# A change to a kernel

A Trainium2 kernel in raw Bass. Each change is traced through the code before it is run; then its result is given, and at the end why.

## The inputs

From the reference program:

~~~python
kernel_name = 'mk_adj_resnorm_d1_adj_r2_1f7e69'
_drawn_inputs = setup_inputs
def setup_inputs(seed: int=0):
    np.random.seed(seed)
    _w = jnp.asarray
    def _rec_inputs():
        import jax
        import jax.numpy as jnp
        _gk = jax.random.key(seed)
        x = -0.0001071 + 1.001 * jax.random.normal(jax.random.fold_in(_gk, 1), (8, 1500, 64), jnp.float32)
        _w = (1.0 + jnp.arange(1500, dtype=jnp.float32)) ** (-0.5)
        _w = _w / _w.mean()
        _pij = jnp.clip(0.0106667 * _w[:, None] * _w[None, :], 0.0, 1.0)
        _a = jax.random.uniform(jax.random.fold_in(_gk, 2), (8, 1500, 1500)) < _pij
        _af = _a.astype(jnp.float32)
        adj = _af
        return (x, adj)
    x, adj = _rec_inputs()
    def _L0_gnn_setup():
        import jax, jax.numpy as jnp
        import numpy as np
        B, N, F = (2, 1500, 64)
        H, OUT, ATT = (4, 16, 16)
        DENSITY = 0.01
        key = jax.random.key(seed)
        ks = jax.random.split(key, 6)
        h = jax.random.normal(ks[0], (B, N, F), dtype=jnp.float32)
        a = (jax.random.uniform(ks[1], (B, N, N)) < DENSITY).astype(jnp.float32)
        glorot = lambda k, shape: jax.random.uniform(k, shape, jnp.float32, -1.0, 1.0) * jnp.sqrt(6.0 / (shape[-2] + shape[-1]))
        kernel = glorot(ks[2], (H, F, OUT))
        attention_kernel = glorot(ks[3], (H, F, ATT))
        attention_kernel_2 = glorot(ks[4], (H, F, ATT))
        bias = jax.random.normal(ks[5], (1, 1, H, OUT), dtype=jnp.float32) * 0.01
        return {'h': h, 'a': a, 'kernel': kernel, 'attention_kernel': attention_kernel, 'attention_kernel_2': attention_kernel_2, 'bias': bias}
    _L0_gnn_all = _L0_gnn_setup()
    _L0_gnn_in = {k: v for k, v in _L0_gnn_all.items() if k in ('kernel', 'attention_kernel', 'attention_kernel_2', 'bias')}
    del _L0_gnn_all
    return {'x': x, 'adj': adj, 'L0_gnn_kernel': _L0_gnn_in['kernel'], 'L0_gnn_attention_kernel': _L0_gnn_in['attention_kernel'], 'L0_gnn_attention_kernel_2': _L0_gnn_in['attention_kernel_2'], 'L0_gnn_bias': _L0_gnn_in['bias']}
def setup_inputs(seed=0):
    import zlib
    import numpy as np
    out = dict(_drawn_inputs(seed))
    spreads = {}
    factors = {'L0_gnn_bias': 7.56}
    for name, (base, spread) in spreads.items():
        noise = np.random.default_rng([zlib.crc32(name.encode()), seed]).standard_normal(out[name].shape)
        drawn = base * np.exp(spread * noise) if base else spread * noise
        out[name] = jnp.asarray(drawn.astype(out[name].dtype))
    for name, factor in factors.items():
        out[name] = (out[name] * factor).astype(out[name].dtype)
    return out
~~~

## The kernel

This version passes the check below. Parts that the changes do not touch are left out, as marked.

~~~python
from contextlib import ExitStack
import concourse.bass as bass
from concourse import mybir
F32 = mybir.dt.float32
BF16 = mybir.dt.bfloat16
I32 = mybir.dt.int32
ALU = mybir.AluOpType
ACT = mybir.ActivationFunctionType
AX_X = mybir.AxisListType.X
P = 128
B, N, F, H, D = 8, 1500, 64, 4, 16
T = 125
NT = N // T
SJ = 4
# ... lines 15 to 22 stand in the diff
GAIN = 4.0
SCALE = 0.05
EPS = 1e-5
SELF_PART = (0, 0, 1, 1, 0, 2)
OTHER_PART = (0, 1, 0, 1, 2, 0)
# ... lines 28 to 34 stand in the diff
CONSTS = 13
STACK_DMAS = 2 * H * len(SELF_PART)
XT_ROUNDS = 2
# ... lines 38 to 47 stand in the diff
            return ctx.enter_context(nc.sbuf_tensor(name, shape, dt))
        def sem(name):
            return ctx.enter_context(nc.semaphore(name))
        w_proj = sb("w_proj", [F, 2 * HF], F32)
        w_val = sb("w_val", [F, HF], F32)
        bias_rep = sb("bias_rep", [P, HF], F32)
        ident = sb("ident", [P, P], F32)
        head_sum = sb("head_sum", [P, 2 * H], F32)
        x_sb = [sb(f"x_sb{p}", [P, NT, F], F32) for p in range(2)]
        xT = sb("xT", [F, N], F32)
        proj = sb("proj", [P, N], F32)
        rest = sb("rest", [P, N], F32)
        parts = [sb(f"part{k}", [P, N], BF16) for k in range(3)]
        self_st = [sb(f"self_st{p}", [KR, H, N], BF16) for p in range(2)]
        other_st = [sb(f"other_st{p}", [KR, H, NPAD], BF16) for p in range(2)]
        vals = [sb(f"vals{p}", [P, NT, H, OW], F32) for p in range(2)]
        stage = sb("stage", [P, SJ, N], F32)
        am1 = [sb(f"am1_{k}", [P, SJ, NPAD], BF16) for k in range(2)]
        shift = sb("shift", [P, H, NT, T], BF16)
        probs = sb("probs", [P, 3, H, W], F32)
        relu_dve = sb("relu_dve", [P, 2, W], F32)
# ... lines 69 to 72 left out
        yb = sb("yb", [P, SJ, HF], F32)
        sq = sb("sq", [P, SJ, HF], F32)
        mean = sb("mean", [P, SJ], F32)
        cent = [sb(f"cent{p}", [P, NT, HF], F32) for p in range(2)]
        var = sb("var", [P, NT], F32)
        rstd = sb("rstd", [P, NT], F32)
# ... lines 79 to 82 left out
        safe = [sb(f"safe{p}", [1, 1], I32) for p in range(2)]
# ... lines 84 to 88 left out
        numer = ctx.enter_context(nc.psum_tensor("numer", [P, 512], F32))
        misc = ctx.enter_context(nc.psum_tensor("misc", [P, 512], F32))
        weights_in = sem("weights_in")
        x_in = sem("x_in")
        stage_in = [sem(f"stage_in{j}") for j in range(SJ)]
        stage_free = sem("stage_free")
        consts = sem("consts")
        misc_full = sem("misc_full")
        misc_free = sem("misc_free")
        splits = sem("splits")
        stacks_in = sem("stacks_in")
        scored = sem("scored")
        half = sem("half")
        leaky_act = sem("leaky_act")
        leaky_dve = sem("leaky_dve")
        masked = sem("masked")
        expd = sem("expd")
        pv_done = sem("pv_done")
        numer_free = sem("numer_free")
        resid = sem("resid")
        squared = sem("squared")
        epi = sem("epi")
        mean_ready = sem("mean_ready")
        centered = sem("centered")
        newton = sem("newton")
        rstd_ready = sem("rstd_ready")
        normed = sem("normed")
# ... lines 116 to 119 left out
        safe_ready = sem("safe_ready")
        big_adj_in = sem("big_adj_in")
        big_scored = sem("big_scored")
        big_read = sem("big_read")
        big_max = sem("big_max")
        big_turned = sem("big_turned")
        big_parts = sem("big_parts")
        shift_in = sem("shift_in")
        shift_zeroed = sem("shift_zeroed")
# ... lines 129 to 137 stand in the diff
                sp.dma_start(x_sb[buf][0:T, :, :],
                             x[b, :, :].rearrange("(j p) f -> p j f", p=T)).then_inc(x_in, 16)
            def load_adj(b, tile, j):
# ... lines 141 to 148 stand in the diff
                                     parts[OTHER_PART[g]][HF + h * D:HF + (h + 1) * D, :]).then_inc(stacks_in, 16)
            sp.sem_inc(shift_zeroed, 16)
            sp.sem_inc(stored[0], 16)
            sp.sem_inc(stored[1], 16)
            load_x(0, 0)
            sp.dma_start(w_proj[:, 0:HF].rearrange("f (h d) -> f h d", h=H),
                         w_self.rearrange("h f d -> f h d")).then_inc(weights_in, 16)
            sp.dma_start(w_proj[:, HF:2 * HF].rearrange("f (h d) -> f h d", h=H),
                         w_other.rearrange("h f d -> f h d")).then_inc(weights_in, 16)
            sp.dma_start(w_val[:, :].rearrange("f (h d) -> f h d", h=H),
                         w_feat.rearrange("h f d -> f h d")).then_inc(weights_in, 16)
            sp.dma_start(bias_rep[:, :],
                         bias.rearrange("a b h d -> (a b) (h d)").broadcast_to([P, HF])).then_inc(weights_in, 16)
            for j in range(SJ):
                load_adj(0, j, j)
            sp.wait_ge(splits, SPLITS - 1)
            sp.wait_ge(consts, CONSTS)
# ... lines 166 to 212 stand in the diff
            pool.sem_inc(normed, 1)
            pool.memset(ident[:, :], 0.0).then_inc(consts, 1)
            pool.memset(head_sum[:, :], 1.0).then_inc(consts, 1)
            pool.memset(shift[:, :, :, :], 0.0).then_inc(consts, 1)
            for p in range(2):
                pool.memset(vals[p][:, :, :, :], 0.0).then_inc(consts, 1)
                pool.memset(other_st[p][:, :, N:NPAD], 0.0).then_inc(consts, 1)
# ... lines 220 to 223 left out
            pool.affine_select(out=head_sum[:, :], in_=head_sum[:, :], compare_op=ALU.is_ge, fill=0.0, base=0,
                               pattern=[[-D, 2 * H]], channel_multiplier=1).then_inc(consts, 1)
# ... lines 226 to 239 left out
            def convert(buf, j):
                pool.sem_inc(gate, 1)
                pool.tensor_scalar(am1[buf][0:T, j, 0:N], stage[0:T, j, :], -1.0, 1.0,
                                   ALU.add, ALU.mult).then_inc(stage_free, 1)
            def split(done):
                pool.sem_inc(gate, 1)
                pool.tensor_scalar(parts[0][:, :], proj[:, :], 1.0, 0.0, ALU.mult, ALU.add).then_inc(splits, 1)
                pool.wait_ge(splits, done + 1)
                pool.tensor_tensor(rest[:, :], proj[:, :], parts[0][:, :], ALU.subtract).then_inc(splits, 1)
                pool.wait_ge(splits, done + 2)
                pool.sem_inc(gate, 1)
                pool.tensor_scalar(parts[1][:, :], rest[:, :], 1.0, 0.0, ALU.mult, ALU.add).then_inc(splits, 1)
                pool.wait_ge(splits, done + 3)
                pool.tensor_tensor(rest[:, :], rest[:, :], parts[1][:, :], ALU.subtract).then_inc(splits, 1)
                pool.wait_ge(splits, done + 4)
                pool.sem_inc(gate, 1)
# ... lines 256 to 294 stand in the diff
            pe.wait_ge(consts, CONSTS)
            pe.wait_ge(weights_in, 64)
            def xT_round(buf, r, n):
                pe.wait_ge(misc_free, n)
                for k in range(3):
                    j = 6 * r + 2 * k
                    m = nc.tensor.transpose(misc[:, k * T:(k + 1) * T],
                                            x_sb[buf][0:T, j:j + 2, :].rearrange("p j f -> p (j f)"),
                                            ident[0:T, 0:T])
                m.then_inc(misc_full, 1)
            def proj_round(r, n):
                pe.wait_ge(misc_free, n)
# ... lines 307 to 324 left out
            def prep_round(buf, r, n, split_done):
                if r < XT_ROUNDS:
                    xT_round(buf, r, n)
                elif r < PROJ_ROUNDS:
                    proj_round(r - XT_ROUNDS, n)
                elif r < VALS_ROUNDS:
                    vals_round(r - PROJ_ROUNDS, n)
                else:
                    norms_round(r - VALS_ROUNDS, n, split_done)
            def out_round(n):
                pe.wait_ge(misc_free, n)
                for j in range(SJ):
                    m = nc.tensor.transpose(misc[0:T, j * P:(j + 1) * P], o_sb[:, j * T:(j + 1) * T], ident[:, :])
                m.then_inc(misc_full, 1)
# ... lines 339 to 454 stand in the diff
            dve.sem_inc(big_read, 1)
            dve.sem_inc(misc_free, 1)
            dve.sem_inc(numer_free, 1)
            dve.sem_inc(pv_done, 3)
            def take(buf, r, n, flags):
                dve.wait_ge(misc_full, n)
                if r < XT_ROUNDS:
# ... lines 462 to 465 left out
                    m.then_inc(misc_free, 1)
# ... lines 467 to 475 left out
                elif r == VALS_ROUNDS:
                    nc.vector.reduce_max(norm[0:T, 0:2 * H],
                                         misc[0:T, 0:NT * 2 * H].rearrange("p (c k) -> p k c", k=2 * H),
                                         axis=AX_X).then_inc(misc_free, 1)
                elif r == VALS_ROUNDS + 1:
                    nc.vector.reduce_max(norm_t[0:2 * H, 0:1], misc[0:2 * H, 0:P], axis=AX_X).then_inc(misc_free, 1)
                else:
                    nc.vector.reduce_max(flag_f[0:1, 0:1], misc[0:1, 0:H], axis=AX_X).then_inc(flag, 1)
                    nc.vector.reduce_max(flag_f[0:1, 1:2], misc[0:1, H:2 * H], axis=AX_X).then_inc(misc_free, 1)
                    dve.wait_ge(misc_free, n + 1)
                    dve.wait_ge(flag, flags + 1)
                    nc.vector.tensor_tensor(flag_f[0:1, 2:3], flag_f[0:1, 0:1], flag_f[0:1, 1:2],
                                            ALU.mult).then_inc(flag, 1)
                    dve.wait_ge(flag, flags + 2)
                    nc.vector.tensor_scalar(flag_f[0:1, 3:4], flag_f[0:1, 2:3], 1.0 / 16, SAFE * SAFE,
# ... lines 491 to 549 stand in the diff
                                            ALU.mult).then_inc(misc_free, 1)
                elif step == 4:
                    dve.wait_ge(misc_free, misc_n + 1)
                    nc.vector.tensor_tensor(ob[0:T, :, :], ob[0:T, :, :],
# ... lines 554 to 632 stand in the diff
    import concourse.bacc as _bacc
    from concourse import mybir as _mybir
    from concourse.bass_utils import run_bass_kernel_spmd as _run
    nc = _bacc.Bacc("TRN2", target_bir_lowering=False, num_devices=1)
    arrays, args = {}, []
# ... lines 638 to 641 left out
    out = nc.dram_tensor("out", (B, N, F), F32, kind="ExternalOutput").ap()
# ... lines 643 to 645 left out
~~~

## The check

Each version is built for the chip and then run in the instruction-level simulator with its race detector on. The run must end, and the outputs must be finite and agree with the reference within bounds. A version can fail by a data race, a semaphore race, a deadlock, NaN or inf, wrong values, a read of memory that it has not written, or a refusal by the build. The simulator fills memory that was never written with NaN and refuses most reads of bytes that still belong to an earlier tile.

## Change 1, to the kernel above

~~~diff
--- before.py
+++ after.py
@@ -15,8 +15,10 @@
 W = SJ * T
 NS = NT // SJ
 NPAD = 1536
-PAIRS = 2 * NT
-QB = NS * PAIRS
+UNITS = H * NT
+UB = NS * UNITS
+BANKS = 6
+LEAD = 4
 HF = H * D
 OW = 32
 BIG = 2.0 ** 100
@@ -28,7 +30,8 @@
 KR = D * len(SELF_PART)
 SAFE = 60.0
 ROOT_STEPS = 3
-NEWTON = NS + 2 + 3 * ROOT_STEPS
+ROOT = 3 + 3 * ROOT_STEPS
+NEWTON = NS + ROOT - 1
 SPLITS = 6
 MAXIMA = NT * H
 PARTS = 7
@@ -38,10 +41,15 @@
 PROJ_ROUNDS = XT_ROUNDS + NS
 VALS_ROUNDS = PROJ_ROUNDS + 2
 PREP_ROUNDS = VALS_ROUNDS + 3
-PREP_AT = [*range(4, 4 + 2 * VALS_ROUNDS, 2), 40, 43, 46]
-OUT_AT = [PAIRS * (s + 1) + 4 for s in range(NS - 1)]
-FINISH_AFTER = (2, 6, 7, 8, 9, 10, 11, 12, 18)
 ROUNDS = PREP_ROUNDS + NS
+PREP_AT = [12, 16, 20, 24, 28, 32, 36, 64, 68, 72]
+OUT_AT = 6
+FINISH_AT = (3, 9, 13, 15, 17, 19, 21, 23, 29)
+ROOT_AT = 33
+_USES = [n for _, n in sorted([(u, n) for n, u in enumerate(PREP_AT)] + [(UNITS * k + OUT_AT, -1 - k) for k in range(NS)])]
+PREP_PLACE = [1 + _USES.index(k) for k in range(PREP_ROUNDS)]
+OUT_PLACE = [1 + _USES.index(-1 - k) for k in range(NS)]
+OUT_PLACE_LAST = [1, 2, 3]
 def gat_layer(nc, x, adj, w_feat, w_self, w_other, bias, out):
     with ExitStack() as ctx:
         def sb(name, shape, dt):
@@ -129,9 +137,16 @@
         gate = sem("gate")
         stored = [sem(f"stored{p}") for p in range(2)]
         block = ctx.enter_context(nc.Block())
-        def at(i, par, per, n):
-            return i * (2 * per) + (par * per + n)
-        NEXT = lambda i, par: 2 * i + 1 if par == 0 else (2 * i + 2) % B
+        def at(b, per, n):
+            return b * per + n
+        def use(b, n):
+            return b * ROUNDS + (PREP_ROUNDS - 1 + n)
+        def batches(eng, batch):
+            batch(0, 0, first=True)
+            with eng.Fori(0, B // 2 - 1) as i:
+                batch(2 * i + 1, 1)
+                batch(2 * i + 2, 0)
+            batch(B - 1, 1, last=True)
         @block.sync
         def _(sp):
             def load_x(b, buf):
@@ -141,8 +156,8 @@
                 sp.dma_start(stage[0:T, j, :], adj[b, tile * T:(tile + 1) * T, :]).then_inc(stage_in[j], 16)
             def stack(buf):
                 for g in range(len(SELF_PART)):
+                    rows = slice(g * D, (g + 1) * D)
                     for h in range(H):
-                        rows = slice(g * D, (g + 1) * D)
                         sp.dma_start(self_st[buf][rows, h, :],
                                      parts[SELF_PART[g]][h * D:(h + 1) * D, :]).then_inc(stacks_in, 16)
                         sp.dma_start(other_st[buf][rows, h, 0:N],
@@ -166,47 +181,55 @@
             stack(0)
             def shift_rows(k):
                 return shift[T + k:T + k + 1, :, :, :].rearrange("p h j n -> p (h j) n")
-            def large_scores(i, par):
+            def large_scores(b):
                 with sp.Fori(0, NT) as t:
-                    sp.wait_ge(big_read, at(i, par, MAXIMA, 1) + t * H)
-                    sp.dma_start(rest[0:T, :], adj[2 * i + par, bass.ts(t, T), :]).then_inc(big_adj_in, 16)
-                sp.wait_ge(big_parts, at(i, par, PARTS, PARTS))
+                    sp.wait_ge(big_read, at(b, MAXIMA, 1) + t * H)
+                    sp.dma_start(rest[0:T, :], adj[b, bass.ts(t, T), :]).then_inc(big_adj_in, 16)
+                sp.wait_ge(big_parts, at(b, PARTS, PARTS))
                 for k in range(3):
                     sp.dma_start(shift_rows(k), max_part[k][:, :]).then_inc(shift_in, 16)
-            with sp.Fori(0, B // 2) as i:
-                for par in range(2):
-                    sp.wait_ge(safe_ready, at(i, par, 1, 1))
-                    sp.sem_inc(gate, 1)
-                    small = sp.value_load(safe[par][0:1, 0:1], min_val=0, max_val=1)
+            def store(b, par):
+                sp.wait_ge(normed, at(b, 1, 2))
+                sp.dma_start(out[b, :, :].rearrange("(j p) f -> p j f", p=T),
+                             cent[par][0:T, :, :]).then_inc(stored[par], 16)
+            def batch(b, par, first=False, last=False):
+                sp.wait_ge(safe_ready, at(b, 1, 1))
+                sp.sem_inc(gate, 1)
+                small = sp.value_load(safe[par][0:1, 0:1], min_val=0, max_val=1)
+                with sp.If(small == 0):
+                    large_scores(b)
+                with sp.Else():
+                    sp.sem_inc(big_adj_in, 16 * NT)
+                    sp.sem_inc(shift_in, 16 * 3)
+                for st in range(NS):
+                    if not (last and st == NS - 1):
+                        for j in range(SJ):
+                            sp.wait_ge(stage_free, at(b, NT, st * SJ + j + SJ + 1))
+                            if st == NS - 1:
+                                load_adj(b + 1, j, j)
+                            else:
+                                load_adj(b, (st + 1) * SJ + j, j)
+                    if st == 0:
+                        if not last:
+                            sp.wait_ge(resid, at(b, NS, 1))
+                            load_x(b + 1, 1 - par)
+                            sp.wait_ge(splits, at(b, SPLITS, 2 * SPLITS - 1))
+                            stack(1 - par)
+                        if not first:
+                            store(b - 1, 1 - par)
+                if last:
+                    store(b, par)
+                else:
                     with sp.If(small == 0):
-                        large_scores(i, par)
-                    with sp.Else():
-                        sp.sem_inc(big_adj_in, 16 * NT)
-                        sp.sem_inc(shift_in, 16 * 3)
-                    sp.wait_ge(resid, at(i, par, NS, 1))
-                    load_x(NEXT(i, par), 1 - par)
-                    for st in range(NS):
-                        last = st == NS - 1
-                        for j in range(SJ):
-                            sp.wait_ge(stage_free, at(i, par, NT, st * SJ + j + SJ + 1))
-                            load_adj(NEXT(i, par) if last else 2 * i + par, j if last else (st + 1) * SJ + j, j)
-                        if st == 1:
-                            sp.wait_ge(splits, at(i, par, SPLITS, 2 * SPLITS - 1))
-                            stack(1 - par)
-                    with sp.If(small == 0):
-                        sp.wait_ge(masked, at(i, par, QB, QB + 1))
+                        sp.wait_ge(masked, at(b, UB, UB + 1))
                         sp.dma_start(shift[T:P, :, :, :].rearrange("p h j n -> p (h j) n"),
                                      zero_row[0:3, :].unsqueeze(1).broadcast_to([3, MAXIMA, T])
                                      ).then_inc(shift_zeroed, 16)
                     with sp.Else():
                         sp.sem_inc(shift_zeroed, 16)
-                    sp.wait_ge(normed, at(i, par, 1, 2))
-                    sp.dma_start(out[2 * i + par, :, :].rearrange("(j p) f -> p j f", p=T),
-                                 cent[par][0:T, :, :]).then_inc(stored[par], 16)
+            batches(sp, batch)
             for p in range(2):
                 sp.wait_ge(stored[p], 16 * (B // 2) + 16)
-            sp.wait_ge(shift_zeroed, 16 * (B + 1))
-            sp.wait_ge(stacks_in, 16 * STACK_DMAS * (B + 1))
         @block.gpsimd
         def _(pool):
             pool.sem_inc(stage_free, SJ)
@@ -256,39 +279,44 @@
                 pool.tensor_scalar(parts[2][:, :], rest[:, :], 1.0, 0.0, ALU.mult, ALU.add).then_inc(splits, 1)
                 pool.wait_ge(splits, done + 5)
                 pool.tensor_tensor(rest[:, :], proj[:, :], proj[:, :], ALU.mult).then_inc(splits, 1)
-            def center(i, par, st):
-                rows = cent[par][0:T, st * SJ:(st + 1) * SJ, :]
-                pool.wait_ge(mean_ready, at(i, par, NS, st + 1))
+            def center(b, par, st):
+                buf = par if st >= 0 else 1 - par
+                rows = cent[buf][0:T, st % NS * SJ:(st % NS + 1) * SJ, :]
+                pool.wait_ge(mean_ready, at(b, NS, st + 1))
                 if st == 0:
-                    pool.wait_ge(stored[par], 16 * i + 16)
-                pool.tensor_tensor(rows, yb[0:T, :, :],
-                                   mean[0:T, :].unsqueeze(2).broadcast_to([T, SJ, HF]),
+                    pool.wait_ge(stored[par], (b - par) * 8 + 16)
+                pool.tensor_tensor(rows, yb[0:T, :, :], mean[0:T, :].unsqueeze(2).broadcast_to([T, SJ, HF]),
                                    ALU.subtract).then_inc(centered, 1)
-                pool.wait_ge(centered, at(i, par, NS, st + 1))
+                pool.wait_ge(centered, at(b, NS, st + 1))
                 pool.tensor_tensor(sq[0:T, :, :], rows, rows, ALU.mult).then_inc(squared, 1)
+            def scale_rows(b, par):
+                pool.wait_ge(rstd_ready, at(b, 1, 1))
+                pool.tensor_tensor(cent[par][0:T, :, :], cent[par][0:T, :, :],
+                                   rstd[0:T, :].unsqueeze(2).broadcast_to([T, NT, HF]), ALU.mult).then_inc(normed, 1)
             pool.wait_ge(misc_free, 1 + PROJ_ROUNDS)
             split(0)
             for j in range(SJ):
                 pool.wait_ge(stage_in[j], 16)
                 convert(0, j)
-            with pool.Fori(0, B // 2) as i:
-                for par in range(2):
-                    for st in range(NS):
-                        pool.wait_ge(masked, at(i, par, QB, st * PAIRS + 1))
+            def batch(b, par, first=False, last=False):
+                for st in range(NS):
+                    if not (last and st == NS - 1):
+                        pool.wait_ge(masked, at(b, UB, st * UNITS + 1))
                         for j in range(SJ):
-                            pool.wait_ge(stage_in[j], at(i, par, 16 * NS, 16 * (st + 2)))
+                            pool.wait_ge(stage_in[j], at(b, 16 * NS, 16 * (st + 2)))
                             convert((par * NS + st + 1) % 2, j)
-                        if st == 0:
-                            pool.wait_ge(misc_free, at(i, par, ROUNDS, PREP_ROUNDS + 1 + PROJ_ROUNDS))
-                            pool.wait_ge(stacks_in, at(i, par, 16 * STACK_DMAS, 16 * STACK_DMAS))
-                            split(at(i, par, SPLITS, SPLITS))
-                        else:
-                            center(i, par, st - 1)
-                    center(i, par, NS - 1)
-                    pool.wait_ge(rstd_ready, at(i, par, 1, 1))
-                    pool.tensor_tensor(cent[par][0:T, :, :], cent[par][0:T, :, :],
-                                       rstd[0:T, :].unsqueeze(2).broadcast_to([T, NT, HF]),
-                                       ALU.mult).then_inc(normed, 1)
+                    if not (first and st == 0):
+                        center(b, par, st - 1)
+                    if st == 0:
+                        if not last:
+                            pool.wait_ge(misc_free, use(b, PREP_PLACE[PROJ_ROUNDS - 1]) + 1)
+                            pool.wait_ge(stacks_in, at(b, 16 * STACK_DMAS, 16 * STACK_DMAS))
+                            split(at(b, SPLITS, SPLITS))
+                        if not first:
+                            scale_rows(b - 1, 1 - par)
+            batches(pool, batch)
+            center(B, 0, -1)
+            scale_rows(B - 1, 1)
         @block.tensor
         def _(pe):
             pe.sem_inc(masked, 1)
@@ -339,116 +367,109 @@
             pe.wait_ge(x_in, 16)
             for r in range(PREP_ROUNDS):
                 prep_round(0, r, r + 1, SPLITS)
-            def scores(q, par):
-                st, c, g = q // PAIRS, (q // 2) % NT, q % 2
-                for k in range(2):
-                    h = 2 * g + k
-                    m = nc.tensor.matmul(z[:, 2 * (q % 3) + k, 0:W], other_st[par][0:KR, h, c * T:c * T + P],
-                                         self_st[par][0:KR, h, st * W:(st + 1) * W], start=True, stop=False,
-                                         skip_group_check=True)
-                m.then_inc(scored, 1)
-            def masks(q, par):
-                st, c, g = q // PAIRS, (q // 2) % NT, q % 2
-                nc.tensor.matmul(z[:, 2 * (q % 3), 0:W], other_st[par][0:KR, 2 * g, c * T:c * T + P],
-                                 self_st[par][0:KR, 2 * g, st * W:(st + 1) * W], start=False, stop=True,
-                                 skip_group_check=True)
-                for k in range(2):
-                    for j in range(SJ):
-                        m = nc.tensor.matmul(z[:, 2 * (q % 3) + k, j * T:(j + 1) * T],
-                                             am1[(par * NS + st) % 2][:, j, c * T:c * T + P],
-                                             shift[:, 2 * g + k, st * SJ + j, :], start=False, stop=True,
-                                             skip_group_check=True)
+            def scores(u, b, par, again=False):
+                st, c, h = u // UNITS, (u // H) % NT, u % H
+                if not again:
+                    pe.wait_ge(expd, at(b, UB, u + 1))
+                m = nc.tensor.matmul(z[:, u % BANKS, 0:W], other_st[par][0:KR, h, c * T:c * T + P],
+                                     self_st[par][0:KR, h, st * W:(st + 1) * W], start=not again, stop=again,
+                                     skip_group_check=True)
+                if not again:
+                    m.then_inc(scored, 1)
+            def masks(u, b, par):
+                st, c, h = u // UNITS, (u // H) % NT, u % H
+                for j in range(SJ):
+                    m = nc.tensor.matmul(z[:, u % BANKS, j * T:(j + 1) * T],
+                                         am1[(par * NS + st) % 2][:, j, c * T:c * T + P],
+                                         shift[:, h, st * SJ + j, :], start=False, stop=True, skip_group_check=True)
                 m.then_inc(masked, 1)
-            def values(c, par, slot):
+            def values(t, b, par):
+                pe.wait_ge(expd, at(b, UB, H * (t + 1) + BANKS))
+                if t % NT == 0:
+                    pe.wait_ge(numer_free, at(b, NS, t // NT + 1))
                 for h in range(H):
-                    m = nc.tensor.matmul(numer[h * OW:(h + 1) * OW, 0:W], vals[par][0:T, c, h, :],
-                                         probs[0:T, slot, h, :], start=c == 0, stop=c == NT - 1,
+                    m = nc.tensor.matmul(numer[h * OW:(h + 1) * OW, 0:W], vals[par][0:T, t % NT, h, :],
+                                         probs[0:T, t % 3, h, :], start=t % NT == 0, stop=t % NT == NT - 1,
                                          skip_group_check=True)
                 m.then_inc(pv_done, 1)
-            def large_scores(i, par):
-                pe.wait_ge(expd, at(i, par, QB, 3))
+            def large_scores(b, par):
+                pe.wait_ge(expd, at(b, UB, BANKS))
                 pe.sem_inc(gate, 1)
                 with pe.Fori(0, NT) as t:
                     for h in range(H):
-                        pe.wait_ge(big_read, at(i, par, MAXIMA, h) + t * H)
+                        pe.wait_ge(big_read, at(b, MAXIMA, h) + t * H)
                         for k in range(NS):
                             m = nc.tensor.matmul(z[0:T, 3 * (h % 2) + k, 0:W],
                                                  self_st[par][0:KR, h, bass.ts(t, T)],
                                                  other_st[par][0:KR, h, k * W:(k + 1) * W], start=True, stop=True,
                                                  skip_group_check=True)
                         m.then_inc(big_scored, 1)
-                pe.wait_ge(big_parts, at(i, par, PARTS, 3))
+                pe.wait_ge(big_parts, at(b, PARTS, 3))
                 nc.tensor.transpose(z[:, 0, 0:P], row_max[:, :], ident[:, :]).then_inc(big_turned, 1)
-                pe.wait_ge(big_parts, at(i, par, PARTS, PARTS))
+                pe.wait_ge(big_parts, at(b, PARTS, PARTS))
+            def batch(b, par, first=False, last=False):
+                pe.wait_ge(stacks_in, at(b, 16 * STACK_DMAS, 16 * STACK_DMAS))
+                pe.wait_ge(safe_ready, at(b, 1, 1))
+                pe.sem_inc(gate, 1)
+                small = pe.value_load(safe[par][0:1, 0:1], min_val=0, max_val=1)
+                with pe.If(small == 0):
+                    large_scores(b, par)
+                with pe.Else():
+                    pe.sem_inc(big_scored, MAXIMA)
+                    pe.sem_inc(big_turned, 1)
+                for u in range(LEAD):
+                    scores(u, b, par)
+                for u in range(UB):
+                    if u == 0:
+                        pe.wait_ge(shift_in, at(b, 48, 48))
+                        pe.wait_ge(shift_zeroed, at(b, 16, 16))
+                    if u % UNITS == 0:
+                        pe.wait_ge(stage_free, at(b, NT, SJ + SJ * (u // UNITS + 1)))
+                    if u % 2 == 0:
+                        pe.wait_ge(leaky_act, at(b, UB // 2, u // 2 + 1))
+                        scores(u, b, par, again=True)
+                    else:
+                        pe.wait_ge(leaky_dve, at(b, UB // 2, u // 2 + 1))
+                    masks(u, b, par)
+                    if u + LEAD < UB:
+                        scores(u + LEAD, b, par)
+                    if u % H == 1:
+                        if u > H:
+                            values(u // H - 1, b, par)
+                        elif not first:
+                            values(NS * NT - 1, b - 1, 1 - par)
+                    if u in PREP_AT and not last:
+                        n = PREP_AT.index(u)
+                        if n == 0:
+                            pe.wait_ge(x_in, at(b, 16, 32))
+                        prep_round(1 - par, n, use(b, PREP_PLACE[n]), at(b, SPLITS, 2 * SPLITS))
+                    if u % UNITS == OUT_AT and not (first and u == OUT_AT):
+                        k = u // UNITS
+                        pe.wait_ge(numer_free, at(b, NS, k + 1))
+                        out_round(use(b, (OUT_PLACE_LAST if last else OUT_PLACE)[k]))
             pe.wait_ge(shift_ready, 1)
-            with pe.Fori(0, B // 2) as i:
-                for par in range(2):
-                    pe.wait_ge(stacks_in, at(i, par, 16 * STACK_DMAS, 16 * STACK_DMAS))
-                    pe.wait_ge(safe_ready, at(i, par, 1, 1))
-                    pe.sem_inc(gate, 1)
-                    small = pe.value_load(safe[par][0:1, 0:1], min_val=0, max_val=1)
-                    with pe.If(small == 0):
-                        large_scores(i, par)
-                    with pe.Else():
-                        pe.sem_inc(big_scored, MAXIMA)
-                        pe.sem_inc(big_turned, 1)
-                    prep, epilogues = 0, 0
-                    for q in range(2):
-                        pe.wait_ge(expd, at(i, par, QB, q + 1))
-                        scores(q, par)
-                    for q in range(QB):
-                        st, c, g = q // PAIRS, (q // 2) % NT, q % 2
-                        if q == 0:
-                            pe.wait_ge(shift_in, at(i, par, 48, 48))
-                            pe.wait_ge(shift_zeroed, at(i, par, 16, 16))
-                        if q % PAIRS == 0:
-                            pe.wait_ge(stage_free, at(i, par, NT, SJ + SJ * (st + 1)))
-                        pe.wait_ge(leaky_act, at(i, par, QB, q + 1))
-                        pe.wait_ge(leaky_dve, at(i, par, QB, q + 1))
-                        masks(q, par)
-                        if q + 2 < QB:
-                            pe.wait_ge(expd, at(i, par, QB, q + 3))
-                            scores(q + 2, par)
-                        if g == 1 and q > 1:
-                            t = q // 2 - 1
-                            pe.wait_ge(expd, at(i, par, QB, q + 2))
-                            if t % NT == 0:
-                                pe.wait_ge(numer_free, at(i, par, NS, t // NT + 1))
-                            values(t % NT, par, t % 3)
-                        if q in PREP_AT:
-                            if prep == 0:
-                                pe.wait_ge(x_in, at(i, par, 16, 32))
-                            prep_round(1 - par, prep, at(i, par, ROUNDS, PREP_ROUNDS + prep + epilogues + 1),
-                                       at(i, par, SPLITS, 2 * SPLITS))
-                            prep += 1
-                        if q in OUT_AT:
-                            pe.wait_ge(numer_free, at(i, par, NS, epilogues + 2))
-                            out_round(at(i, par, ROUNDS, PREP_ROUNDS + prep + epilogues + 1))
-                            epilogues += 1
-                    pe.wait_ge(expd, at(i, par, QB, QB + 3))
-                    values(NT - 1, par, (NS * NT - 1) % 3)
-                    pe.wait_ge(numer_free, at(i, par, NS, NS + 1))
-                    out_round(at(i, par, ROUNDS, PREP_ROUNDS + ROUNDS))
+            batches(pe, batch)
+            values(NS * NT - 1, B - 1, 1)
+            pe.wait_ge(numer_free, at(B, NS, 1))
+            out_round(use(B - 1, NS + 1))
         @block.scalar
         def _(act):
-            act.sem_inc(expd, 3)
-            def leaky(q):
-                bank = z[0:T, 2 * (q % 3), 0:W]
+            act.sem_inc(expd, BANKS)
+            def relu(u, b):
+                bank = z[0:T, u % BANKS, 0:W]
+                act.wait_ge(scored, at(b, UB, u + 1))
                 nc.scalar.activation(bank, bank, ACT.Relu, scale=GAIN).then_inc(leaky_act, 1)
-            with act.Fori(0, B // 2) as i:
-                for par in range(2):
-                    act.wait_ge(scored, at(i, par, QB, 1))
-                    leaky(0)
-                    for q in range(QB):
-                        if q + 1 < QB:
-                            act.wait_ge(scored, at(i, par, QB, q + 2))
-                            leaky(q + 1)
-                        act.wait_ge(masked, at(i, par, QB, q + 2))
-                        if q % 2 == 0:
-                            act.wait_ge(pv_done, at(i, par, NS * NT, q // 2 + 1))
-                        nc.scalar.activation(probs[0:T, (q // 2) % 3, 2 * (q % 2):2 * (q % 2) + 2, :],
-                                             z[0:T, 2 * (q % 3):2 * (q % 3) + 2, 0:W], ACT.Exp,
-                                             scale=SCALE).then_inc(expd, 1)
+            def batch(b, par, first=False, last=False):
+                relu(0, b)
+                for u in range(UB):
+                    if u % 2 == 0 and u + 2 < UB:
+                        relu(u + 2, b)
+                    act.wait_ge(masked, at(b, UB, u + 2))
+                    if u % H == 0:
+                        act.wait_ge(pv_done, at(b, NS * NT, u // H + 1))
+                    nc.scalar.activation(probs[0:T, (u // H) % 3, u % H, :], z[0:T, u % BANKS, 0:W], ACT.Exp,
+                                         scale=SCALE).then_inc(expd, 1)
+            batches(act, batch)
         @block.vector
         def _(dve):
             dve.sem_inc(resid, 1)
@@ -491,59 +512,59 @@
                                             ALU.mult, ALU.is_le).then_inc(flag, 1)
                     dve.wait_ge(flag, flags + 3)
                     nc.vector.tensor_copy(safe[buf][0:1, 0:1], flag_f[0:1, 3:4]).then_inc(safe_ready, 1)
-            def large_scores(i, par):
+            def large_scores(b):
                 with dve.Fori(0, NT) as t:
-                    dve.wait_ge(big_adj_in, at(i, par, 16 * NT, 16) + t * 16)
+                    dve.wait_ge(big_adj_in, at(b, 16 * NT, 16) + t * 16)
                     nc.vector.tensor_scalar(rest[0:T, :], rest[0:T, :], -1.0, BIG,
                                             ALU.add, ALU.mult).then_inc(big_max, 1)
                     for h in range(H):
-                        dve.wait_ge(big_max, at(i, par, MAXIMA + NT, h + 1) + t * (H + 1))
-                        dve.wait_ge(big_scored, at(i, par, MAXIMA, h + 1) + t * H)
+                        dve.wait_ge(big_max, at(b, MAXIMA + NT, h + 1) + t * (H + 1))
+                        dve.wait_ge(big_scored, at(b, MAXIMA, h + 1) + t * H)
                         nc.vector.tensor_tensor(proj[0:T, :].rearrange("p (k n) -> p k n", k=NS),
                                                 z[0:T, 3 * (h % 2):3 * (h % 2) + 3, 0:W],
                                                 rest[0:T, :].rearrange("p (k n) -> p k n", k=NS),
                                                 ALU.add).then_inc(big_read, 1)
-                        dve.wait_ge(big_read, at(i, par, MAXIMA, h + 2) + t * H)
+                        dve.wait_ge(big_read, at(b, MAXIMA, h + 2) + t * H)
                         nc.vector.reduce_max(row_max[0:T, bass.ds(h * NT + t, 1)], proj[0:T, :],
                                              axis=AX_X).then_inc(big_max, 1)
                 mx, tmp = row_max[0:T, 0:MAXIMA], row_tmp[0:T, 0:MAXIMA]
-                dve.wait_ge(big_max, at(i, par, MAXIMA + NT, MAXIMA + NT))
+                dve.wait_ge(big_max, at(b, MAXIMA + NT, MAXIMA + NT))
                 nc.vector.tensor_scalar(tmp, mx, -BIG / 1024, None, ALU.is_gt).then_inc(big_parts, 1)
-                dve.wait_ge(big_parts, at(i, par, PARTS, 1))
+                dve.wait_ge(big_parts, at(b, PARTS, 1))
                 nc.vector.scalar_tensor_tensor(tmp, mx, -1.0, tmp, ALU.mult, ALU.mult).then_inc(big_parts, 1)
-                dve.wait_ge(big_parts, at(i, par, PARTS, 2))
+                dve.wait_ge(big_parts, at(b, PARTS, 2))
                 nc.vector.scalar_tensor_tensor(mx, tmp, 1.0 + GAIN, tmp, ALU.mult, ALU.min).then_inc(big_parts, 1)
-                dve.wait_ge(big_turned, at(i, par, 1, 1))
+                dve.wait_ge(big_turned, at(b, 1, 1))
                 turned, left = z[0:MAXIMA, 0, 0:T], row_tmp[0:MAXIMA, 0:T]
                 nc.vector.tensor_copy(max_part[0][:, :], turned).then_inc(big_parts, 1)
-                dve.wait_ge(big_parts, at(i, par, PARTS, 4))
+                dve.wait_ge(big_parts, at(b, PARTS, 4))
                 nc.vector.tensor_tensor(left, turned, max_part[0][:, :], ALU.subtract).then_inc(big_parts, 1)
-                dve.wait_ge(big_parts, at(i, par, PARTS, 5))
+                dve.wait_ge(big_parts, at(b, PARTS, 5))
                 nc.vector.tensor_copy(max_part[1][:, :], left).then_inc(big_parts, 1)
-                dve.wait_ge(big_parts, at(i, par, PARTS, 6))
+                dve.wait_ge(big_parts, at(b, PARTS, 6))
                 nc.vector.tensor_tensor(max_part[2][:, :], left, max_part[1][:, :],
                                         ALU.subtract).then_inc(big_parts, 1)
-            def leaky(q, i, par):
-                bank = z[0:T, 2 * (q % 3) + 1, 0:W]
-                dve.wait_ge(scored, at(i, par, QB, q + 1))
-                nc.vector.tensor_scalar(relu_dve[0:T, q % 2, :], bank, 0.0, GAIN,
+            def leaky(u, b):
+                bank, v = z[0:T, u % BANKS, 0:W], u // 2
+                dve.wait_ge(scored, at(b, UB, u + 1))
+                nc.vector.tensor_scalar(relu_dve[0:T, v % 2, :], bank, 0.0, GAIN,
                                         ALU.max, ALU.mult).then_inc(half, 1)
-                dve.wait_ge(half, at(i, par, QB, q + 1))
-                nc.vector.tensor_tensor(bank, bank, relu_dve[0:T, q % 2, :],
-                                        ALU.add).then_inc(leaky_dve, 1)
-            def finish(step, st, i, par, misc_n):
+                dve.wait_ge(half, at(b, UB // 2, v + 1))
+                nc.vector.tensor_tensor(bank, bank, relu_dve[0:T, v % 2, :], ALU.add).then_inc(leaky_dve, 1)
+            def finish(step, st, b, par, misc_n):
+                buf, t0 = par if st >= 0 else 1 - par, st % NS * SJ
                 summed = misc[0:T, 0:SJ * P].rearrange("p (j c) -> p j c", c=OW)
                 if step == 0:
-                    dve.wait_ge(pv_done, at(i, par, NS * NT, (st + 1) * NT + 3))
+                    dve.wait_ge(pv_done, at(b, NS * NT, (st + 1) * NT + 3))
                     nc.vector.tensor_copy(o_sb[:, :], numer[:, 0:W]).then_inc(numer_free, 1)
                 elif step == 1:
                     dve.wait_ge(misc_full, misc_n)
                     nc.vector.tensor_scalar(den[0:T, :], summed[:, :, D], 1e-30, None, ALU.max).then_inc(epi, 1)
                 elif step == 2:
-                    dve.wait_ge(epi, at(i, par, 4 * NS, 4 * st + 1))
+                    dve.wait_ge(epi, at(b, 4 * NS, 4 * st + 1))
                     nc.vector.reciprocal(rden[0:T, :], den[0:T, :]).then_inc(epi, 1)
                 elif step == 3:
-                    dve.wait_ge(epi, at(i, par, 4 * NS, 4 * st + 2))
+                    dve.wait_ge(epi, at(b, 4 * NS, 4 * st + 2))
                     nc.vector.tensor_tensor(ob[0:T, :, :].rearrange("p j (h d) -> p (j h) d", d=D),
                                             summed[:, :, 0:D],
                                             rden[0:T, :].unsqueeze(2).broadcast_to([T, SJ * H, D]),
@@ -554,79 +575,70 @@
                                             bias_rep[0:T, :].unsqueeze(1).broadcast_to([T, SJ, HF]),
                                             ALU.add).then_inc(epi, 1)
                 elif step == 5:
-                    dve.wait_ge(epi, at(i, par, 4 * NS, 4 * st + 3))
+                    dve.wait_ge(epi, at(b, 4 * NS, 4 * st + 3))
                     nc.vector.scalar_tensor_tensor(yb[0:T, :, :], ob[0:T, :, :], 0.0,
-                                                   x_sb[par][0:T, st * SJ:(st + 1) * SJ, :], ALU.max,
+                                                   x_sb[buf][0:T, t0:t0 + SJ, :], ALU.max,
                                                    ALU.add).then_inc(resid, 1)
                 elif step == 6:
-                    dve.wait_ge(resid, at(i, par, NS, st + 2))
+                    dve.wait_ge(resid, at(b, NS, st + 2))
                     nc.vector.reduce_sum(mean[0:T, :], yb[0:T, :, :], axis=AX_X).then_inc(epi, 1)
                 elif step == 7:
-                    dve.wait_ge(epi, at(i, par, 4 * NS, 4 * st + 4))
+                    dve.wait_ge(epi, at(b, 4 * NS, 4 * st + 4))
                     nc.vector.tensor_scalar(mean[0:T, :], mean[0:T, :], 1.0 / HF, None,
                                             ALU.mult).then_inc(mean_ready, 1)
                 elif step == 8:
-                    dve.wait_ge(squared, at(i, par, NS, st + 1))
-                    nc.vector.reduce_sum(var[0:T, st * SJ:(st + 1) * SJ], sq[0:T, :, :],
+                    dve.wait_ge(squared, at(b, NS, st + 1))
+                    nc.vector.reduce_sum(var[0:T, t0:t0 + SJ], sq[0:T, :, :],
                                          axis=AX_X).then_inc(newton, 1)
-            def inverse_root(i, par):
-                n = [NS]
-                def before():
-                    dve.wait_ge(newton, at(i, par, NEWTON, n[0]))
-                    n[0] += 1
+            def inverse_root(step, b):
                 v, y, t = var[0:T, :], rstd[0:T, :], nwt[0:T, :]
-                before()
-                nc.vector.tensor_scalar(v, v, 1.0 / HF, EPS, ALU.mult, ALU.add).then_inc(newton, 1)
-                before()
-                dve.wait_ge(normed, at(i, par, 1, 1))
-                nc.vector.tensor_scalar(t.bitcast(I32), v.bitcast(I32), 1, None,
-                                        ALU.logical_shift_right).then_inc(newton, 1)
-                before()
-                nc.vector.tensor_scalar(y.bitcast(I32), t.bitcast(I32), -1.0, float(0x5F3759DF),
-                                        ALU.mult, ALU.add).then_inc(newton, 1)
-                for step in range(ROOT_STEPS):
-                    before()
+                dve.wait_ge(newton, at(b, NEWTON, NS + step))
+                if step == 0:
+                    nc.vector.tensor_scalar(v, v, 1.0 / HF, EPS, ALU.mult, ALU.add).then_inc(newton, 1)
+                elif step == 1:
+                    nc.vector.tensor_scalar(t.bitcast(I32), v.bitcast(I32), 1, None,
+                                            ALU.logical_shift_right).then_inc(newton, 1)
+                elif step == 2:
+                    dve.wait_ge(normed, at(b, 1, 1))
+                    nc.vector.tensor_scalar(y.bitcast(I32), t.bitcast(I32), -1.0, float(0x5F3759DF),
+                                            ALU.mult, ALU.add).then_inc(newton, 1)
+                elif step % 3 == 0:
                     nc.vector.tensor_tensor(t, y, y, ALU.mult).then_inc(newton, 1)
-                    before()
+                elif step % 3 == 1:
                     nc.vector.scalar_tensor_tensor(t, t, -0.5, v, ALU.mult, ALU.mult).then_inc(newton, 1)
-                    before()
+                else:
                     nc.vector.scalar_tensor_tensor(y, t, 1.5, y, ALU.add, ALU.mult
-                                                   ).then_inc(*((rstd_ready, 1) if step == ROOT_STEPS - 1
-                                                                else (newton, 1)))
-                assert n[0] == NEWTON + 1
+                                                   ).then_inc(rstd_ready if step == ROOT - 1 else newton, 1)
             dve.wait_ge(consts, CONSTS)
             dve.wait_ge(pads, 4)
             for r in range(PREP_ROUNDS):
                 take(0, r, r + 1, 0)
-            with dve.Fori(0, B // 2) as i:
-                for par in range(2):
-                    dve.wait_ge(safe_ready, at(i, par, 1, 1))
-                    dve.sem_inc(gate, 1)
-                    small = dve.value_load(safe[par][0:1, 0:1], min_val=0, max_val=1)
-                    with dve.If(small == 0):
-                        large_scores(i, par)
-                    with dve.Else():
-                        dve.sem_inc(big_read, MAXIMA)
-                        dve.sem_inc(big_max, MAXIMA + NT)
-                        dve.sem_inc(big_parts, PARTS)
-                    prep, epilogues = 0, 0
-                    for q in range(QB):
-                        leaky(q, i, par)
-                        if q - 1 in PREP_AT:
-                            take(1 - par, prep, at(i, par, ROUNDS, PREP_ROUNDS + prep + epilogues + 1),
-                                 at(i, par, 3, 3))
-                            prep += 1
-                        if q - 2 in OUT_AT:
-                            epilogues += 1
-                            late = prep + epilogues
-                        for step, dq in enumerate(FINISH_AFTER):
-                            st = (q - dq) // PAIRS - 1
-                            if q >= PAIRS + 1 and (q - dq) % PAIRS == 0 and 0 <= st < NS - 1:
-                                finish(step, st, i, par,
-                                       at(i, par, ROUNDS, PREP_ROUNDS + late) if step else None)
-                    for step in range(9):
-                        finish(step, NS - 1, i, par, at(i, par, ROUNDS, PREP_ROUNDS + ROUNDS))
-                    inverse_root(i, par)
+            def batch(b, par, first=False, last=False):
+                dve.wait_ge(safe_ready, at(b, 1, 1))
+                dve.sem_inc(gate, 1)
+                small = dve.value_load(safe[par][0:1, 0:1], min_val=0, max_val=1)
+                with dve.If(small == 0):
+                    large_scores(b)
+                with dve.Else():
+                    dve.sem_inc(big_read, MAXIMA)
+                    dve.sem_inc(big_max, MAXIMA + NT)
+                    dve.sem_inc(big_parts, PARTS)
+                for u in range(1, UB, 2):
+                    leaky(u, b)
+                    if u - 3 in PREP_AT and not last:
+                        n = PREP_AT.index(u - 3)
+                        take(1 - par, n, use(b, PREP_PLACE[n]), at(b, 3, 3))
+                    k = u // UNITS
+                    if u % UNITS in FINISH_AT and not (first and k == 0):
+                        finish(FINISH_AT.index(u % UNITS), k - 1, b, par,
+                               use(b, (OUT_PLACE_LAST if last else OUT_PLACE)[k]))
+                    if u - ROOT_AT in range(0, 2 * ROOT, 2) and not first:
+                        inverse_root((u - ROOT_AT) // 2, b - 1)
+            batches(dve, batch)
+            for step in range(len(FINISH_AT)):
+                finish(step, -1, B, 0, use(B - 1, NS + 1))
+            for step in range(ROOT):
+                inverse_root(step, B - 1)
 _INS = ["x", "adj", "L0_gnn_kernel", "L0_gnn_attention_kernel", "L0_gnn_attention_kernel_2", "L0_gnn_bias"]
 def kernel(**inputs):
     import numpy as _np
~~~

### Trace

1. The diff, hunk by hunk.
- Constants: PAIRS/QB become UNITS = 48 and UB = 144; BANKS = 6, LEAD = 4.
- ROOT = 12 and NEWTON = 14; new PREP_AT, OUT_AT, FINISH_AT, ROOT_AT and the place tables for `misc`.
- `at`, `use`, `batches`: batch 0 and batch 7 are peeled, with a loop of three trips between.
- sync: loads, `stack`, `store` of the previous batch, `shift_zeroed`.
- gpsimd: `center`, `scale_rows` deferred into the next batch.
- tensor: one head per unit in bank `u % 6`; even units get a second score matmul; `values`, `out_round`, `prep_round` are placed by unit.
- scalar: Relu on even units, one Exp per unit.
- vector: `leaky` on odd units, `take`, `finish`, `inverse_root` placed by unit, with the last group of a batch finished in the next one.

2. Place tables. XT_ROUNDS 2 + NS 3 = 5, VALS_ROUNDS 7, PREP_ROUNDS 10, ROUNDS 13. Sorted uses: out at 6, preps at 12, 16, 20, 24, 28, 32, 36, out at 54, preps at 64, 68, 72, out at 102. So PREP_PLACE = 2..8, 10, 11, 12 and OUT_PLACE = 1, 9, 13. `use(b, n)` = 13b + 9 + n. The prologue takes 1..10. Batch 0 skips place 1 and starts at use(0,2) = 11, ending at 22; batch 1 starts at 23. Batch 6 ends at 100; batch 7 uses 101, 102, 103, and the tail uses 104. The numbers are continuous.

3. Banks of `z`: can `scores` overwrite a bank still being read? It waits `expd >= at(b, UB, u + 1)`, and `act.sem_inc(expd, BANKS)` starts the count at 6. For u = 6 in batch 0 this is 7, so unit 0's Exp is done. For u = 143 it is 144, so units 0..137 are done. The Exp is each bank's last reader, so this is ordered.

4. Accumulation in a bank. An even unit gets Relu(4z) in place, then PE waits `leaky_act` and adds z again with `start=False`, giving z + 4 relu(z). An odd unit gets the same from `relu_dve` plus the bank. The Trainium skill's PSUM page says engine writes leave the written bits alone and a later matmul adds where they are set; the first matmul set them. The masks therefore add onto the right value. Act's wait is `masked >= u + 2` with one seed, which is unit u exactly.

5. `probs` slots. `values(t)` waits `expd >= 4(t+1) + 6`, so units up to 4t + 3 are done. Act waits `pv_done >= u // 4 + 1` with a seed of 3, so at t = 3 the count 4 means values(0) has finished. Slot t % 3 is safe, also at t = 35, which is issued at u = 1 of the next batch.

6. Adjacency staging. Pool seeds `stage_free` with 4 and converts 4, making 8; PE at u = 0 needs 8, at u = 48 needs 12 and at u = 96 needs 16. Pool reaches these at masked 1 and 49, so batch 0 moves. In batch 0, `split` waits `misc_free >= use(0,6) + 1 = 16`, reached after the take of prep 4 at u = 31; PE needs nothing from `splits` before u = 68. No cycle arises in batch 0.

7. Handover into batch 1. SP issues or counts `shift_zeroed` at the end of batch 0, giving 32, which PE wants at u = 0. The take at u = 75 raises `safe_ready` to 2. `finish(0, -1, ...)` at u = 3 waits `pv_done >= 36 + 3`, met by values(35) at PE u = 1. It raises `numer_free` to 4, which PE wants at u = 6 for its out round. PE issues `out_round(use(1,1))`, use 23. These links hold.

8. `misc` in batch 1, with real numbers. Question: does each use of `misc` get drained on Vector before Vector waits for the following use? Vector seeds `misc_free` with 1 and each drained use adds 1, so before use 23 is drained the count is 23. (Some middle take lines are left out, but the last take waits `misc_free >= n + 1` after its own increment, which fixes the count.) PE at u = 12 runs `prep_round` with n = 0, reaching `xT_round` with `pe.wait_ge(misc_free, n)`, n = use(1,2) = 24. So PE stops until use 23 is drained.

9. Who drains use 23? `finish` step 3 carries `ALU.mult).then_inc(misc_free, 1)`. FINISH_AT[3] = 15, so it runs in Vector's iteration u = 15. In that same iteration, the code first does `leaky(15)`, then `if u - 3 in PREP_AT and not last`, where 15 - 3 = 12 is PREP_AT[0]. So `take(0, 0, 24, ...)` is issued before the `finish` line below it. `take` opens with `dve.wait_ge(misc_full, n)`, n = 24.

10. `misc_full` is 22 after batch 0 and 23 after the out round at PE u = 6. It reaches 24 only from the `m.then_inc(misc_full, 1)` of the very xT_round that PE holds behind `misc_free >= 24`. Vector waits for PE's 24th fill; PE waits for Vector's drain of use 23, which sits behind Vector's wait in program order. Neither stream can pass. `leaky(15)` before it needs `scores(15)`, issued by PE at u = 11, so Vector does arrive there.

11. Could this be avoided elsewhere? Batch 0 escapes because `not (first and u == OUT_AT)` skips the out round and `not (first and k == 0)` skips the finish. Group k = 1 is in order: its out round is at 54, its drain at 63, and the next prep at 64. Batch 7 has no takes. Batches 1 to 6 all carry the 12/15 collision, and batch 1 meets it on every schedule.

12. Remaining places, briefly. `center(B, 0, -1)` picks buffer 1 and waits on `mean_ready` for the previous batch's count, in step with `finish` at st = -1. `inverse_root` waits NS + step: 3 to 14 over twelve steps, with NEWTON = 14 (three sums plus eleven increments). Nothing there fails before step 10.

13. Weighing: no ordering fault was found in batch 0, and the new operands stay in the engines' reach. The certain fault is the circular wait between Tensor at u = 12 and Vector at u = 15 of batch 1, so the forecast is a run that stops there.

Verdict before the run: it deadlocks (chance of passing: 3 in 100).

### Result

The version deadlocked.

~~~text
DeadlockException: Deadlock detected!
simulate(): machine quiescent with 10 timeline(s) still parked — deadlock:
  Core 0: PE waits for SP, SP waits for DVE, DVE waits for PE.
  The program has branches, so an instruction said to be still to come may never run.
  Core 0: PE is stuck at I-2970 (RegisterAlu, just before kernel.py:329): x_in (Sem101) is 32 and must be >= 48. SP I-348 (DMACopy, kernel.py:153) would add 16, but comes 1 instruction after I-13472, where SP is stuck; 1 more instruction would add to it.
  Core 0: SP is stuck at I-13472 (FusedRegOps, just before kernel.py:153): resid (Sem120) is 3 and must be >= 4. DVE I-11311 (TensorScalarPtr, kernel.py:579) would add 1, but comes 17 instructions after I-11279, where DVE is stuck; 9 more instructions would add to it.
  Core 0: DVE is stuck at I-11279 (TensorCopy, kernel.py:484): misc_full (Sem108) is 23 and must be >= 24. PE I-2897 (Matmult, kernel.py:365) adds 1 on each pass of its loop, and PE is stuck in that loop at I-2970; 29 more instructions would add to it.
  Core 0: ACT is stuck at I-8475 (Activation, kernel.py:470): masked (Sem116) is 158 and must be >
~~~

## Trying a fix

Steps 9 and 10 found Vector's half: at u = 15 of batch 1 its `take` waits for `misc_full` 24 with 23 there. Tensor, however, stops one wait earlier, at u = 12, on `x_in`: 32, needs 48. SP's `load_x(2, 0)` would raise it but waits for `resid` 4 and sees 3, the seed plus batch 0's two groups. The next `resid` is finish step 5, `FINISH_AT[5]` = 19, behind Vector's `take`. ACT's line is cut after `masked` 158, which equals 1 + 144 + 13. The new `PREP_AT`, together with the deferred `finish` steps, sets this off. The first prep must follow both the `misc` drain at 15 and the `x_sb` read at 19. Swapping `take` and `finish` at 15 would leave `resid` at 3, and loosening `resid` would overwrite `x_sb`. Starting at 16 puts the `take` at 19, ahead of `finish`; starting at 20 satisfies both.

~~~diff
--- before.py
+++ after.py
@@ -43,5 +43,5 @@
 PREP_ROUNDS = VALS_ROUNDS + 3
 ROUNDS = PREP_ROUNDS + NS
-PREP_AT = [12, 16, 20, 24, 28, 32, 36, 64, 68, 72]
+PREP_AT = [20, 24, 28, 32, 36, 40, 44, 64, 68, 72]
 OUT_AT = 6
 FINISH_AT = (3, 9, 13, 15, 17, 19, 21, 23, 29)
~~~

Finish step 3 at 15 and step 5 at 19 now precede the first `take` at 23, so SP can load x and Tensor can fill `misc`. The seventh `take` is at 47, before the out round at 54, so the place tables keep their values. `split` starts after the `take` at 39, still before the need at 64; `scale_rows` and the store after 55 still feed unit 96. The main risk is a race or wrong value in later batches that the deadlock hid. Chance of passing: 77 in 100.

The patched version passed the check.

The pass confirms that starting the preps at 20 ends the stall and that nothing behind it fails the check; the patched version was not run on a chip. The patch cures the fault and keeps the deferral, giving up eight units of lead for the first seven preps. That `split` is "still before the need at 64" guesses at the left-out `norms_round`. Putting `finish` ahead of `take` and starting at 16 is another candidate, not run.

## Why change 1 failed

The rule comes from the code: each engine meets its waits in program order, so a wait may not stand ahead of the step that its own signal depends on, directly or through another engine. Before the change, Vector ran all nine `finish` steps of the last group at the batch's end, before the next batch's first `take`. A chip would hang too; the Trainium skill's page on debugging hangs lists unsatisfiable semaphore waits as a cause.

The trace in hindsight. The forecast was right, but the ring blamed is not the reported one. Steps 8 to 10 decided it, correctly placing Vector at u = 15 before its finish. Step 8, "So PE stops until use 23 is drained", is false: PE stops earlier, at its `x_in` wait. Step 10, "that PE holds behind `misc_free >= 24`", and step 13, "between Tensor at u = 12 and Vector", fail likewise: SP is in the ring. So does step 11, "batch 1 meets it on every schedule": PE parks before its `misc_free` wait. The `misc_free` ring is a real second fault, never reached; the patched version lacks it too, draining at 15 before the take at 23. Step 6, "PE needs nothing from `splits` before u = 68", rested on left-out `norms_round`, first called at u = 64. The result settles nothing there.

To carry over. When work is deferred into the next batch, list every semaphore that the moved steps raise (`resid` and `misc_free` are the two that close a ring here), and follow each through third engines to waits placed earlier in the same streams.
